# A change to a kernel

A Trainium2 kernel in raw Bass. Each change is traced through the code before it is run; then its result is given, and at the end why.

## The inputs

The reference program's inputs, by name, type and shape:

~~~text
x: float32 [2048, 512]
src: int32 [32768]
dst: int32 [32768]
edge_attr_16: float32 [32768, 16]
edge_attr_64: float32 [32768, 64]
L0_gnn_Wq: float32 [512, 512]
L0_gnn_bq: float32 [512]
L0_gnn_Wk: float32 [512, 512]
L0_gnn_bk: float32 [512]
L0_gnn_Wv: float32 [512, 512]
L0_gnn_bv: float32 [512]
L0_gnn_Wo: float32 [512, 512]
L0_gnn_bo: float32 [512]
L0_gnn_We: float32 [16, 8]
L0_gnn_be: float32 [8]
L0_mix_Wq: float32 [512, 512]
L0_mix_Wk: float32 [512, 512]
L0_mix_Wv: float32 [512, 512]
L0_mix_Wo: float32 [512, 512]
L0_mix_bo: float32 [512]
L0_mix_proj: float32 [266, 64]
L0_ffn_Wq: float32 [512, 512]
L0_ffn_Wgate: float32 [512, 4]
L0_ffn_Wk: float32 [512, 512]
L0_ffn_Wv: float32 [512, 512]
L0_ffn_Wb: float32 [512, 8]
L0_ffn_Wa: float32 [512, 8]
L0_ffn_A_log: float32 [8]
L0_ffn_dt_bias: float32 [8]
L0_ffn_Wg: float32 [512, 512]
L0_ffn_o_norm_weight: float32 [64]
L0_ffn_Wo: float32 [512, 512]
L1_gnn_W_e: float32 [64, 512]
L1_gnn_b_e: float32 [512]
L1_gnn_W1: float32 [512, 1024]
L1_gnn_b1: float32 [1024]
L1_gnn_g1: float32 [1024]
L1_gnn_beta1: float32 [1024]
L1_gnn_W2: float32 [1024, 512]
L1_gnn_b2: float32 [512]
L1_gnn_g2: float32 [512]
L1_gnn_beta2: float32 [512]
L1_gnn_eps: float32 []
L1_mix_W_qkv: float32 [1536, 512]
L1_mix_W_proj: float32 [512, 512]
L1_mix_b_proj: float32 [512]
L1_ffn_gate_weight: float32 [1, 512, 8]
L1_ffn_experts: float32 [8, 512, 512]
~~~

## The kernel

This version passes the check below. Parts that the changes do not touch are left out, as marked.

~~~python
import numpy as np
import concourse.bass as bass
from concourse import mybir
from contextlib import ExitStack
F32 = mybir.dt.float32
I32 = mybir.dt.int32
F32H = mybir.dt.float32r
BF16 = mybir.dt.bfloat16
ALU = mybir.AluOpType
AF = mybir.ActivationFunctionType
AX = mybir.AxisListType
P = 128
N, D = 2048, 512
NT = N // P
KC = D // P
H, HD = 8, 64
HV = HD + 2
G = 64
E = 32768
EC = E // P
NK = 16
HALVES = 2
GW = G // HALVES
TG = 2
EG = EC // TG + NT
# ... lines 26 to 66 left out
    at, n = {}, 0
    for name, a in parts.items():
        at[name] = (n, a.shape[1])
# ... lines 70 to 74 left out
    def up(self, by=1):
        self.total += by
        return self.sem, by
    def at(self, n):
        return self.sem, self.base + n
    def now(self):
        return self.sem, self.base + self.total
class Signals:
    def __init__(self, nc, ctx):
        self.nc, self.ctx, self.idle, self.n = nc, ctx, {"": [], "hw": [], "sw": []}, 0
    def take(self, kind=""):
        if not self.idle[kind]:
            self.n += 1
            self.idle[kind].append(Signal(self.ctx.enter_context(self.nc.semaphore(f"signal_{kind}{self.n}"))))
        return self.idle[kind].pop(0)
    def several(self, n, kind=""):
        return [self.take(kind) for _ in range(n)]
# ... lines 92 to 117 left out
def program(nc, I, const_at, out):
    PE, ACT, DVE, POOL, SP = nc.tensor, nc.scalar, nc.vector, nc.gpsimd, nc.sync
    everyone = (PE, ACT, DVE, POOL, SP)
    ctx = ExitStack()
    with ctx:
        sig = Signals(nc, ctx)
        pairs = [ctx.enter_context(nc.psum_tensor(f"bank{2 * i}", [P, 2, 512], F32)) for i in range(4)]
        bank = [pairs[i // 2][:, i % 2, :] for i in range(8)]
# ... lines 126 to 151 left out
        def tensors(s, stage):
            def sb(name, shape, dt=F32):
                return s.enter_context(nc.sbuf_tensor(f"{stage}_{name}", shape, dt))
# ... lines 155 to 160 left out
        def const(name):
            a, w = const_at[name]
            return C[:, a:a + w]
# ... lines 164 to 168 left out
        for i in range(4):
            SP.dma_start(X[:, 4 * i:4 * i + 4, :], x_tiles[:, 4 * i:4 * i + 4, :]).then_inc(*x_in[i].up(16))
            if i == 0:
                SP.dma_start(C[:, :], I["const"][:, 0:cw]).then_inc(*c_in.up(16))
# ... lines 173 to 183 left out
        sb = tensors(perf, "perf")
# ... lines 185 to 200 left out
        sb = tensors(early, "sort")
# ... lines 202 to 223 left out
        hot, run = (va2[:, i * NK * EC:(i + 1) * NK * EC].rearrange("p (b c) -> p b c", b=NK) for i in range(2))
# ... lines 225 to 253 left out
        def add_offset(first, last):
            part = rec0[:, first:last, 0:H]
            POOL.tensor_tensor(part, part, rep(be[:, :], last - first), ALU.add).then_inc(*offset.up())
# ... lines 257 to 259 left out
        def sync():
# ... lines 261 to 265 left out
            def attributes(i):
                SP.wait_ge(*turned.at(4 * (i - 1)))
# ... lines 268 to 293 left out
        def pool():
# ... lines 295 to 309 left out
            for c in range(FIRST_ROWS):
                if c % 8 == 0:
                    POOL.wait_ge(*added.at(c // 8 + 1))
# ... lines 313 to 316 left out
        def tensor():
            PE.wait_ge(*c_in.at(16))
            def edge_bias(j):
                if j == 0:
                    PE.wait_ge(*we_in.at(16 * 8))
                PE.wait_ge(*copied.at(j + 1))
                if j >= 2:
                    PE.wait_ge(*added.at(j - 1))
# ... lines 325 to 327 left out
            def squares(b):
# ... lines 329 to 333 left out
                a.then_inc(*summed.up())
# ... lines 335 to 350 left out
            for i in range(NF):
# ... lines 352 to 365 left out
                if i >= 1:
                    PE.wait_ge(*copied.at(i))
                PE.transpose(bank[2][:, 0:P], ea[:, i // 4 % 2, 8 * (i % 4):8 * (i % 4) + 8, :].rearrange("p a b -> p (a b)"),
                             ident).then_inc(*turned.up())
# ... lines 370 to 382 left out
        def scalar():
            def edge_bias(j):
                ACT.wait_ge(*biased.at(j + 1))
                ACT.activation(rec0[:, 8 * j:8 * j + 8, 0:H], bank[3 + j % 2][:, 0:64].rearrange("p (a b) -> p a b", b=H),
                               AF.Copy).then_inc(*added.up())
# ... lines 388 to 391 left out
            def gather_sums(b):
                ACT.wait_ge(*summed.at(b + 1))
                ACT.activation(sq[:, 4 * b % SQ, :], bank[5], AF.Copy).then_inc(*gathered.up())
            def set_diagonal(b):
                side, m = b // 4, b % 4
                ACT.wait_ge(*sums_turned.at(b + 1))
                ACT.activation(diag[:, side, :, 2 * m:2 * m + 2].rearrange("p (n k) i -> p n k i", n=4),
                               bank[6].rearrange("p (k n c) -> p n k c", k=4, n=4)[:, :, :, 0:2], AF.Copy,
                               scale=-0.5 * dn * dn).then_inc(*diagonal.up())
            for i in range(NF):
# ... lines 402 to 407 left out
                if i >= SQ:
                    ACT.wait_ge(*summed.at((i - SQ) // 4 + 1))
                    if (i - SQ) % 4 == 0:
                        ACT.wait_ge(*sums_turned.at((i - SQ) // 4 + 1))
                ACT.activation(sq[:, i % SQ, :], bank[i % 2], AF.Square).then_inc(*squared.up())
# ... lines 413 to 416 left out
                ACT.wait_ge(*turned.at(i + 1))
                if i >= 2:
                    ACT.wait_ge(*biased.at(i - 1))
                ACT.activation(eaT[:, i % 2, :], bank[2][:, 0:P], AF.Copy).then_inc(*copied.up())
# ... lines 421 to 525 left out
        sb = tensors(late, "mix")
# ... lines 527 to 564 left out
        def pool():
            POOL.wait_ge(*added.at(NF))
# ... lines 567 to 606 left out
        def tensor():
# ... lines 608 to 619 left out
            PE.wait_ge(*added.at(NF))
# ... lines 621 to 734 left out
        def scalar():
# ... lines 736 to 745 left out
            for n in range(NP):
# ... lines 747 to 750 left out
                for i in range(2):
                    ACT.activation(ex[:, n % 4, i, :], pairs[n % 2][:, i, 0:M], AF.Exp, bias=mk[:, t, 2 * p + i:2 * p + i + 1],
                                   scale=-1.0).then_inc(*exped.up())
            def query_exp(n):
# ... lines 755 to 760 left out
                for i in range(2):
                    ACT.activation(ex[:, n % 4, i, :], pairs[n % 2][:, i, 0:M], AF.Exp, bias=t1[:, n % 4, 1, i:i + 1],
                                   scale=-1.0).then_inc(*q_exped.up())
# ... lines 764 to 876 left out
        PER, SOME = 16, 4
# ... lines 878 to 882 left out
        bias = biased.enter_context(nc.sbuf_tensor("bias", [P, NT, HALVES, H, GW], F32))
# ... lines 884 to 887 left out
        with ExitStack() as s:
            sb = tensors(s, "bias")
            rec = sb("rec", [P, 3, PER, R0])
            hot = sb("hot", [P, 2, PER, P])
# ... lines 892 to 896 left out
            far = sb("far", [P, 2, SOME, P])
            cleared, rec1_set, apart, prepared, picked, by_pool, by_dve, summed, added = signals = sig.several(9)
            rec_in = sig.several(3, "hw")
# ... lines 900 to 902 left out
            def sync():
                for g in range(EB // PER):
                    if g >= 3:
                        SP.wait_ge(*summed.at((g - 2) * PER // TG))
                    SP.dma_start(rec[:, g % 3, :, :], table[:, g * PER:(g + 1) * PER, :]).then_inc(*rec_in[g % 3].up(16))
# ... lines 908 to 913 left out
            def scalar():
                def near(b):
                    g, ks = tiles_of(b)
                    ACT.wait_ge(*apart.at(b + 1))
                    if b * SOME >= 2 * PER:
                        ACT.wait_ge(*summed.at((b * SOME - 2 * PER + SOME) // TG))
                    ACT.activation(hot[:, g % 2, ks, :], far[:, b % 2, :, :], AF.Relu, bias=1.0, scale=-1.0
                                   ).then_inc(*prepared.up())
                for b in range(blocks):
                    g, ks = tiles_of(b)
                    ACT.wait_ge(*rec_in[g % 3].at(16 * (g // 3 + 1)))
                    if b >= 2:
                        ACT.wait_ge(*prepared.at(b - 1))
                    for k in range(SOME):
                        a = ACT.activation(far[:, b % 2, k, :], const("iota"), AF.Square,
                                           bias=rec[:, g % 3, ks.start + k, H:H + 1], scale=-1.0)
                    a.then_inc(*apart.up())
# ... lines 931 to 940 left out
            def multiply(engine, u, signal):
                i = TG * u
                g, k, q = i // PER, i % PER, i % 8
                engine.wait_ge(*picked.at(i // SOME + 1))
                if i >= 8:
                    engine.wait_ge(*summed.at((i - 8) // TG + 1))
# ... lines 947 to 950 left out
            def tensor():
                for u in range(groups):
                    i = TG * u
                    PE.wait_ge(*prepared.at(i // SOME + 1))
                    if by_vector(u):
                        PE.wait_ge(*by_dve.at(u // 5 + 1))
                    else:
                        PE.wait_ge(*by_pool.at(u - u // 5 + 1))
                    if u >= 8:
                        PE.wait_ge(*added.at(u - 7))
# ... lines 961 to 963 left out
                    a.then_inc(*summed.up())
            def vector():
                def pick(b):
                    g, ks = tiles_of(b)
                    DVE.wait_ge(*rec_in[g % 3].at(16 * (g // 3 + 1)))
                    if b * SOME >= 2 * PER:
                        DVE.wait_ge(*summed.at((b * SOME - 2 * PER + SOME) // TG))
                    DVE.tensor_tensor(col[:, g % 2, ks, :], rep(const("iota")[:, 0:GW], SOME), mid(rec[:, g % 3, ks, H + 1], GW),
                                      ALU.is_equal).then_inc(*picked.up())
# ... lines 973 to 976 left out
                for u in range(groups):
# ... lines 978 to 984 left out
                    DVE.wait_ge(*summed.at(u + 1))
                    if u >= 1:
                        DVE.wait_ge(*added.at(u))
                    DVE.tensor_tensor(flat[:, bass.ds(at, W)], flat[:, bass.ds(at, W)], bank[u % 8][:, 0:W],
                                      ALU.add).then_inc(*added.up())
# ... lines 990 to 997 left out
        with ExitStack() as s:
# ... lines 999 to 1048 left out
            def scalar():
# ... lines 1050 to 1058 left out
                def unit(u):
                    g, side, m = unit_of(u)
                    to, offset_, scale = ((qT, bq, HD ** -0.5), (kT, bk, 1.0))[side]
# ... lines 1062 to 1064 left out
                    ACT.activation(to[:, g % 2, m, :], bank[6 + u % 2][:, 0:2 * P], AF.Identity, bias=offset_[:, m:m + 1],
                                   scale=scale).then_inc(*unit_free.up())
                for u in range(8):
                    unit(u)
                for t in range(STEPS):
# ... lines 1070 to 1078 left out
                    if 1 <= t <= NT:
                        ACT.wait_ge(*turned.at(t))
# ... lines 1081 to 1098 left out
            def pool():
# ... lines 1100 to 1108 left out
                def ahead(n):
# ... lines 1110 to 1114 left out
                    if t >= 1 and n % ROWS in (2, 4, 6):
                        POOL.wait_ge(*{2: turned, 4: mixed, 6: projected}[n % ROWS].at(t))
# ... lines 1117 to 1119 left out
            def tensor():
# ... lines 1121 to 1142 left out
                for t in range(STEPS):
# ... lines 1144 to 1159 left out
                    if 1 <= t <= NT:
# ... lines 1161 to 1163 left out
                        a.then_inc(*turned.up())
# ... lines 1165 to 1167 left out
                    if 1 <= t <= NT:
                        PE.wait_ge(*pT_ready.at(t))
                        PE.wait_ge(*v_ready.at(t))
                        if t >= 3:
                            PE.wait_ge(*copied.at(t - 2))
# ... lines 1173 to 1196 left out
            def vector():
# ... lines 1198 to 1219 left out
                for t in range(STEPS):
# ... lines 1221 to 1225 left out
                    if t < NT:
# ... lines 1227 to 1233 left out
                        a.then_inc(*raw.up())
                        DVE.wait_ge(*raw.at(t + 1))
# ... lines 1236 to 1240 left out
                    if t < NT:
# ... lines 1242 to 1248 left out
                        if t >= 2:
                            DVE.wait_ge(*turned.at(t - 1))
# ... lines 1251 to 1257 left out
                    if 2 <= t < NT + 2:
                        u = t - 2
                        DVE.wait_ge(*multiplied.at(u + 1))
                        DVE.tensor_copy(sm[:, u, :], main_bank(u)[:, 0:20]).then_inc(*copied.up())
# ... lines 1262 to 1284 left out
        with ExitStack() as s:
# ... lines 1286 to 1306 left out
            product, active, squared, summed, variance, inverse, halved, scaled, placed = signals = sig.several(9)
            slots_out = sig.several(RING, "sw")
            slotg_out = sig.take("sw")
            def sync():
# ... lines 1311 to 1317 left out
                for t in range(EARLY_GATES):
                    SP.wait_ge(*active.at(3 * NT + t + 1))
                    SP.dma_start(gate_rows[t * P:(t + 1) * P, :], gates[:, t, :]).then_inc(*gates_out.up(16))
            def tensor():
                for n in range(3 * NT):
# ... lines 1323 to 1327 left out
                    if n >= BANKS:
                        PE.wait_ge(*active.at(n - BANKS + 1))
# ... lines 1330 to 1334 left out
                for t in range(EARLY_GATES):
                    n = 3 * NT + t
                    PE.wait_ge(*active.at(n - BANKS + 1))
# ... lines 1338 to 1341 left out
            def scalar():
# ... lines 1343 to 1346 left out
                ACT.activation(gt[:, 0, :, :], sm[:, :, 4:12], AF.Exp, scale=-1.0).then_inc(*beta_e.up())
                ACT.wait_ge(*size.at(1))
                ACT.activation(gt[:, 3, :, :], gt[:, 2, :, :], AF.Exp, scale=-1.0).then_inc(*soft_e.up())
# ... lines 1350 to 1353 left out
                for t in range(NT):
# ... lines 1355 to 1357 left out
                    for k in range(3):
                        n = 3 * t + k
                        ACT.wait_ge(*product.at(n + 1))
                        ACT.activation(rw[:, r, k * D:(k + 1) * D], bank[3 + n % BANKS], AF.Silu).then_inc(*active.up())
                    ACT.wait_ge(*active.at(3 * t + 2))
                    if t >= 2:
                        ACT.wait_ge(*summed.at(t - 1))
                    ACT.activation(sq[:, t % 2, :], rw[:, r, 0:2 * D], AF.Square).then_inc(*squared.up())
                for t in range(EARLY_GATES):
                    n = 3 * NT + t
                    ACT.wait_ge(*product.at(n + 1))
                    ACT.activation(gates[:, t, :], bank[3 + n % BANKS], AF.Silu).then_inc(*active.up())
            def pool():
                def put(t):
                    POOL.wait_ge(*active.at(3 * t + 3))
# ... lines 1373 to 1395 left out
            def sums(t):
                r = t % RING
                DVE.wait_ge(*squared.at(t + 1))
                DVE.tensor_reduce(ss[:, r, :], sq[:, t % 2, :].rearrange("p (h d) -> p h d", d=HD), AX.X,
                                  ALU.add).then_inc(*summed.up())
                DVE.wait_ge(*summed.at(t + 1))
                DVE.tensor_scalar(ss[:, r, :], ss[:, r, :], 1.0, 1e-6, ALU.mult, ALU.add).then_inc(*variance.up())
            def scale(t):
# ... lines 1404 to 1486 left out
        keep = layer.enter_context(nc.sbuf_tensor("keep", [P, 8 * D], F32))
        with ExitStack() as s:
# ... lines 1489 to 1532 left out
            masked, turned, kq_ready, decay_sum, decay_ready, weighed, gram, BA_ready, kd_ready, low_masked = ahead
# ... lines 1534 to 1571 left out
            for q in range(NBT):
# ... lines 1573 to 1575 left out
                for k in range(30, 0, -1):
                    at = 0.75 + (7.3 if q else 3.0) * (31 - k) / 31
                    part = at - int(at)
                    part = part + 0.5 if part < 0.18 else 0.76 + 0.66 * (part - 0.18)
# ... lines 1580 to 1602 left out
            def sync():
                for _, what, n in plan:
                    if what == "load qk":
                        if n >= 3:
                            SP.wait_ge(*turned.at(2 * (n - 3) + 2))
# ... lines 1608 to 1615 left out
                    if what == "B out":
                        SP.wait_ge(*BA_ready.at(2 * n + 2))
                        for b in range(4):
                            part = slice(32 * b, 32 * b + 32)
# ... lines 1620 to 1631 left out
                    if what == "UL in":
# ... lines 1633 to 1638 left out
                        for b in range(4):
                            part = slice(32 * b, 32 * b + 32)
                            SP.dma_start(U[part, at, :, part], block_rows(sol_u, q, tt, b)).then_inc(*ul_in[at].up(16))
# ... lines 1642 to 1650 left out
                    if what == "gate weights":
                        SP.wait_ge(*turned.at(NC))
# ... lines 1653 to 1668 left out
            def pool():
# ... lines 1670 to 1672 left out
                POOL.tensor_copy(after_half[:, :], const("after"))
                POOL.tensor_copy(mask_bits[:, 0, :], ident)
                POOL.tensor_copy(mask_bits[:, 1, :], const("outside")).then_inc(*tables.up())
# ... lines 1676 to 1702 left out
            def scalar():
# ... lines 1704 to 1706 left out
                for _, what, n in plan:
# ... lines 1708 to 1724 left out
                    if what == "kq":
                        ACT.wait_ge(*turned.at(n + 1))
# ... lines 1727 to 1757 left out
                    if what == "T copy":
                        ACT.wait_ge(*T_done.at(n + 1))
                        ACT.activation(U[0:64, t % 2, hs, 64:128], bank[3][0:64, 256:512].rearrange("p (h n) -> p h n", h=HG),
                                       AF.Copy, scale=-1.0).then_inc(*T_ready.up())
                    if what == "w":
# ... lines 1763 to 1765 left out
                        ACT.activation(flat4(w[:, :, :]), MA[:, 256:512], AF.Copy, scale=-1.0).then_inc(*w_ready.up())
            def tensor():
                PE.wait_ge(*rates_in.at(16))
                for i, c in enumerate(("upto", "ones", "after")):
                    PE.matmul(bank[i][:, 0:ST * H], const(c), gt[:, :, H:2 * H], start=True, stop=True).then_inc(*rates.up())
                PE.wait_ge(*factors.at(3))
                for _, what, n in plan:
# ... lines 1773 to 1785 left out
                    if what not in ("turn", "decay", "gram", "Z", "U", "Zb and T", "through", "solve", "sums"):
                        continue
                    if what == "Zb and T":
# ... lines 1789 to 1809 left out
                        continue
# ... lines 1811 to 1813 left out
                    ends = ((slice(0, 64), MA), (slice(64, 128), MB))
                    if what == "turn":
# ... lines 1816 to 1825 left out
                        a.then_inc(*turned.up())
# ... lines 1827 to 1839 left out
                    if what == "gram":
# ... lines 1841 to 1845 left out
                        for i in range(2):
                            for e, half in enumerate((slice(0, 64), slice(64, 128))):
# ... lines 1848 to 1908 left out
            def vector():
# ... lines 1910 to 1914 left out
                for _, what, n in plan:
# ... lines 1916 to 1936 left out
                    if what not in ("BA", "r", "state", "o"):
                        continue
# ... lines 1939 to 1997 left out
        with ExitStack() as s:
# ... lines 1999 to 2014 left out
            (first_part, mixed, squared, summed, variance, inverse, weighed, gated, ready, o_turned, oT_ready, projected,
             ended) = merged = sig.several(13)
            (stats, aggregated, variance2, inverse2, normed, shifted, begun, turned, moved, eps_set) = of_norm = sig.several(10)
            zeroed, k_done, v_done, k_ready, v_ready, kv_sum, kv_ready = of_sums = sig.several(7)
            plan = []
            for t in range(NT):
                for what, at in (("gather", -2.5), ("weigh", -0.9), ("mix", 0.0), ("square", 0.1), ("reduce", 0.22), ("pow", 0.3),
                                 ("scale", 0.45), ("turn", 0.7), ("oT", 0.8), ("project", 1.0), ("add", 1.32), ("stats", 1.34),
                                 ("pow 2", 1.4), ("norm", 1.6), ("shift", 1.7), ("store", 1.8), ("begin", 1.85), ("turn 2", 2.02),
                                 ("xnT", 2.1), ("K", 2.3), ("k", 2.55), ("V", 2.6), ("v", 2.9), ("kv", 3.3)):
                    plan.append((t + at, what, t))
# ... lines 2026 to 2028 left out
            def sync():
# ... lines 2030 to 2038 left out
                for _, what, t in plan:
# ... lines 2040 to 2042 left out
                    if what == "scale" and t == NT - 1:
# ... lines 2044 to 2048 left out
                    if what == "gather" and 4 <= t < NT - LATE_GATES:
# ... lines 2050 to 2054 left out
            def pool():
                for _, what, t in plan:
                    q = t % 4
                    if what == "gather":
# ... lines 2059 to 2091 left out
            def tensor():
# ... lines 2093 to 2097 left out
                for _, what, t in plan:
                    q = t % 4
                    if what == "turn":
# ... lines 2101 to 2116 left out
                    if what == "turn 2":
# ... lines 2118 to 2124 left out
                        a.then_inc(*turned.up())
# ... lines 2126 to 2145 left out
            def scalar():
# ... lines 2147 to 2153 left out
                for _, what, t in plan:
                    q = t % 4
                    if what == "square":
                        ACT.wait_ge(*mixed.at(t + 1))
                        ACT.activation(ab[:, q, 1, :], ab[:, q, 0, :], AF.Square).then_inc(*squared.up())
# ... lines 2159 to 2165 left out
                    if what == "begin":
# ... lines 2167 to 2169 left out
                        ACT.activation(acc[:, t, :], xn[:, t % 2, :], AF.Copy, scale=epsr[:, 0:1]).then_inc(*begun.up())
                    if what == "xnT":
                        ACT.wait_ge(*turned.at(t + 1))
# ... lines 2173 to 2182 left out
            def vector():
                DVE.wait_ge(*eps_in.at(16))
                DVE.tensor_scalar(epsr[:, :], epsr[:, :], 1.0, None, ALU.add).then_inc(*eps_set.up())
                for _, what, t in plan:
# ... lines 2187 to 2194 left out
                    if what == "reduce":
                        DVE.wait_ge(*squared.at(t + 1))
                        DVE.tensor_reduce(ss[:, q, :], ab[:, q, 1, :].rearrange("p (h d) -> p h d", d=HD), AX.X,
                                          ALU.add).then_inc(*summed.up())
                        DVE.wait_ge(*summed.at(t + 1))
# ... lines 2200 to 2202 left out
                    if what == "scale":
# ... lines 2204 to 2218 left out
                    if what == "norm":
                        DVE.wait_ge(*inverse2.at(t + 1))
                        if t >= 2:
                            DVE.wait_ge(*turned.at(t - 1))
# ... lines 2223 to 2233 left out
                for p_ in range(KC):
                    for j in range(2):
                        half, at = slice(j * HD, (j + 1) * HD), (p_ % 2 * 2 + j) * HV
# ... lines 2237 to 2244 left out
        rec = keep[:, 0:3 * PER * R1].rearrange("p (a k w) -> p a k w", a=3, k=PER)
        table = sorted_edge.rearrange("(p n) w -> p n w", p=P)
        rec_in = sig.several(3, "hw")
        with ExitStack() as s:
# ... lines 2249 to 2253 left out
            rec2 = sb("rec", [P, RB, R1])
            sc_edge, attr_in = sig.several(CB, "sw"), sig.several(CB, "hw")
            extra_in, blanked = of_edges = sig.several(2)
            (offset, q_done, q_ready, product, plus, inverse, normed, o_turned, oT_ready, projected,
             ended) = signals = sig.several(11)
            plan = []
            for i in range(NT):
                plan.append((i - 8 if i < 4 else i - 3.75, "Q", i))
                plan.append((i - 7.5 if i < 4 else i - 3.4, "q", i))
            for t in range(NT):
                for what, at in (("product", 0.0), ("o", 0.25), ("turn", 1.1), ("oT", 1.2), ("project", 1.5), ("add", 1.95)):
                    plan.append((t + at, what, t))
            plan.sort(key=lambda x: x[0])
            def sync():
# ... lines 2268 to 2277 left out
                for g in range(3):
                    SP.dma_start(rec[:, g, :, :], table[:, g * PER:(g + 1) * PER, :]).then_inc(*rec_in[g].up(16))
# ... lines 2280 to 2292 left out
            def tensor():
                PE.wait_ge(*late_in.at(32))
                for _, what, t in plan:
# ... lines 2296 to 2312 left out
                    if what == "turn":
# ... lines 2314 to 2348 left out
                        DVE.wait_ge(*inverse.at(t + 1))
                        if t >= 2:
                            DVE.wait_ge(*o_turned.at(t - 1))
                        DVE.tensor_tensor(o[:, t % 2, :].rearrange("p (a h d) -> p a h d", a=2, h=4), sums[:, :, :, 0:HD],
                                          r3.unsqueeze(3).broadcast_to([P, 2, 4, HD]), ALU.mult).then_inc(*normed.up())
                    if what == "add":
                        DVE.wait_ge(*projected.at(t + 1))
                        DVE.wait_ge(*offset.at(t + 1))
                        DVE.tensor_tensor(X[:, t, :], X[:, t, :], bank[7], ALU.add).then_inc(*ended.up())
            sync()
            pool()
            tensor()
            scalar()
            vector()
            meet(everyone, ("", signals + of_edges), ("hw", [late_in, bo_in] + attr_in), ("sw", sc_edge))
        layer.close()
        w1 = conv_layer.enter_context(nc.sbuf_tensor("mlp_w1", [P, KC, 2 * D], F32))
        w2 = keep[:, :].rearrange("p (c n) -> p c n", c=2 * KC)
        vec = conv_layer.enter_context(nc.sbuf_tensor("mlp_vec", [P, 6, 2 * KC], F32))
        wg = conv_layer.enter_context(nc.sbuf_tensor("wg3", [P, KC, FE], F32))
        w1_in, w2_in, vec_in, wg_in = sig.several(4, "hw")
        with ExitStack() as s:
            sb = tensors(s, "conv")
            we = sb("we", [P, D])
            HALF = PER // 2
            hot = sb("hot", [P, 2, PER, P], F32H)
            src = sb("src", [P, 4, 2, D])
# ... lines 2376 to 2399 stand in the diff
                    SP.dma_start(we[64 * j:64 * j + 64, :], I["L1_gnn_W_e"]).then_inc(*we_in.up(16))
# ... lines 2401 to 2407 stand in the diff
                    if g == 4:
                        SP.dma_start(w1[:, :, :], rows(I["L1_gnn_W1"])).then_inc(*w1_in.up(16))
                        with nc.allow_non_contiguous_dma(reason="small columns"):
                            for i, (n, w) in enumerate((("b1", 8), ("g1", 8), ("beta1", 8), ("b2", 4), ("g2", 4), ("beta2", 4))):
                                SP.dma_start(vec[:, i, 0:w], I["L1_gnn_" + n].rearrange("(c p) -> p c", p=P)).then_inc(*vec_in.up(16))
                        SP.dma_start(wg[:, :, :], rows(I["L1_ffn_gate_weight"][0])).then_inc(*wg_in.up(16))
            def pool():
                for _, what, n in plan:
                    if what == "gather":
                        g, k = n // HALF, 2 * (n % HALF)
                        POOL.wait_ge(*rec_in[g % 3].at(16 * (g // 3 + 1)))
                        if n >= 4:
                            POOL.wait_ge(*raw.at(n - 3))
                        for j in range(2):
                            POOL.indirect_dma_start(
                                out=src[:, n % 4, j, :], out_offset=None, in_=xn_rows,
                                in_offset=bass.IndirectOffsetOnAxis(ap=rec[:, g % 3, k + j, 65:66].bitcast(I32), axis=0)
                            ).then_inc(*src_in[n % 4].up(16))
# ... lines 2426 to 2432 stand in the diff
                        PE.wait_ge(*packed.at(g + 1))
                        if n >= 3:
                            PE.wait_ge(*raw.at(n - 2))
                        PE.transpose(bank[2 + 2 * q][:, 0:P], att[:, g % 2, k // 2, :], ident).then_inc(*turned.up())
                    if what == "edge":
                        PE.wait_ge(*copied.at(n + 1))
                        for j in range(2):
                            half = slice(64 * j, 64 * j + 64)
                            a = PE.matmul(bank[2 + 2 * q + j][:, :], eT[half, q, :], we[half, :], start=True, stop=True)
# ... lines 2442 to 2448 stand in the diff
                            for j in range(2):
                                a = PE.matmul(bank[n % 2][:, :], hot[:, g % 2, k + j, :].bitcast(F32), msg[:, q, j, :],
                                              start=j == 0, stop=j == 1)
# ... lines 2452 to 2465 stand in the diff
                        if n >= 2:
                            ACT.wait_ge(*turned.at((n - 1) * HALF))
                        ACT.activation(att[:, n % 2, :, :].rearrange("p h (j w) -> p (h j) w", j=2), rec[:, n % 3, :, 0:64],
                                       AF.Copy).then_inc(*packed.up())
                    if what == "eT":
                        ACT.wait_ge(*turned.at(n + 1))
                        if n >= 3:
                            ACT.wait_ge(*edge_part.at(n - 2))
                        ACT.activation(eT[:, q, :], bank[2 + 2 * q][:, 0:P], AF.Copy).then_inc(*copied.up())
                    if what == "relu":
                        ACT.wait_ge(*raw.at(n + 1))
# ... lines 2477 to 2487 stand in the diff
                        g, ks = i // PER, slice(i % PER, i % PER + SOME)
                        DVE.wait_ge(*rec_in[g % 3].at(16 * (g // 3 + 1)))
# ... lines 2490 to 2496 stand in the diff
                        if n >= 3:
                            DVE.wait_ge(*summed.at(n - 2))
# ... lines 2499 to 2507 stand in the diff
                            _, starts = nc.values_load_multi_w_load_instructions(
                                bucket[0:1, 1, n:n + 4], engines=(mybir.EngineType.DVE,), min_val=0, max_val=(NT - 1) * D,
                                skip_runtime_bounds_check_because="the sort has bounded them")
                        at = starts[n % 4]
                        DVE.wait_ge(*summed.at(n + 1))
                        if n >= 1:
                            DVE.wait_ge(*added.at(n))
                        DVE.tensor_tensor(flat[:, bass.ds(at, D)], flat[:, bass.ds(at, D)], bank[n % 2][:, :],
                                          ALU.add).then_inc(*added.up())
            sync()
            pool()
            tensor()
            scalar()
            vector()
            meet(everyone, ("", signals), ("hw", [we_in] + rec_in), ("sw", src_in))
        layer = conv_layer
        NB = N // 512
        mlp = ExitStack()
        sb = tensors(mlp, "mlp")
        hT = sb("hT", [P, KC, N])
        h1 = sb("h1", [P, 2 * KC, N])
        outs = (2 * KC, KC)
        st = [sb(f"st{i}", [P, outs[i], NB, 6]) for i in range(2)]
        mv = [sb(f"mv{i}", [P, outs[i], 2]) for i in range(2)]
        turned, by_act, by_dve, back, ended = moves = sig.several(5)
        product, biased, stats, aggregated, variance, inverse, own, factors, activated = layers = [sig.several(2) for _ in range(9)]
# ... lines 2534 to 2547 left out
        def weights(x):
            if x < 4:
                for sign in (by_act, by_dve):
# ... lines 2551 to 2572 left out
        def columns(nb):
            return slice(nb * 512, (nb + 1) * 512)
        def moved(t):
            return (by_act, by_dve)[t % 2].at(t // 2 + 1)
        def tensor():
            def turn(nb):
                for t in range(4 * nb, 4 * nb + 4):
# ... lines 2580 to 2583 left out
                    a.then_inc(*turned.up())
            turn(0)
            turn(1)
            PE.wait_ge(*w1_in.at(16))
            for i in range(2 * KC * NB):
# ... lines 2589 to 2598 left out
                if i + 2 < NB:
                    turn(i + 2)
# ... lines 2601 to 2664 left out
        def scalar():
            for t in range(0, NT, 2):
                ACT.wait_ge(*turned.at(t + 1))
                ACT.activation(hT[:, :, t * P:(t + 1) * P], bank[4 + t % 4].rearrange("p (c n) -> p c n", c=KC),
                               AF.Copy).then_inc(*by_act.up())
            ACT.wait_ge(*vec_in.at(96))
            for i in range(2):
                def activate(m, part=slice(0, N)):
                    ACT.wait_ge(*factors[i].at(m + 1))
                    ACT.activation(dst[i][:, m, part], dst[i][:, m, part], AF.Silu, bias=mv[i][:, m, 0:1],
                                   scale=mv[i][:, m, 1:2]).then_inc(*activated[i].up())
                for n in range(outs[i] * NB):
                    m, nb = n // NB, n % NB
                    ACT.wait_ge(*product[i].at(n + 1))
                    ACT.activation(dst[i][:, m, columns(nb)], bank[4 * i + n % 4], AF.Identity,
                                   bias=vec[:, 3 * i, m:m + 1]).then_inc(*biased[i].up())
# ... lines 2681 to 2696 left out
        def vector():
            for t in range(1, NT, 2):
                DVE.wait_ge(*turned.at(t + 1))
                DVE.tensor_copy(hT[:, :, t * P:(t + 1) * P], bank[4 + t % 4].rearrange("p (c n) -> p c n", c=KC)
                                ).then_inc(*by_dve.up())
# ... lines 2702 to 2706 left out
            for i in range(2):
                v = 3 * i
                for n in range(outs[i] * NB):
# ... lines 2710 to 2715 left out
                    if nb < NB - 1:
                        continue
# ... lines 2718 to 2762 left out
        with ExitStack() as s:
# ... lines 2764 to 2777 left out
            (own, by_partition, over_all, equals, counted_equals, chosen, counted, marked, weighed, told, numbered,
             cleared) = signals = sig.several(12)
# ... lines 2780 to 2782 left out
            turned, xT_ready, product, ye_ready = of_experts = sig.several(4)
            def pool():
# ... lines 2785 to 2790 left out
                def bring(t):
                    if t >= 4:
                        POOL.wait_ge(*turned.at(t - 3))
# ... lines 2794 to 2808 left out
            def tensor():
# ... lines 2810 to 2825 left out
                def turn(t):
# ... lines 2827 to 2831 left out
                    a.then_inc(*turned.up())
                turn(0)
                turn(1)
                for t in range(NT):
# ... lines 2836 to 2844 left out
                    if t + 2 < NT:
                        turn(t + 2)
            def scalar():
                ACT.wait_ge(*xn_kept.now())
                for t in range(NT):
                    ACT.wait_ge(*turned.at(t + 1))
# ... lines 2851 to 2859 left out
            def vector():
# ... lines 2861 to 2869 left out
                for i in range(ROUNDS):
                    now, after = held[:, i % 2, :, :], held[:, (i + 1) % 2, 0, :]
                    k = ROUNDS - 1 - i
                    digits = const("digits")[:, 3 * k:3 * k + 3].unsqueeze(2).broadcast_to([P, 3, FE])
# ... lines 2874 to 2886 left out
                DVE.tensor_tensor(V["win"], V["g"], mid(least, NT), ALU.is_equal).then_inc(*equals.up())
# ... lines 2888 to 2912 left out
                step(DVE.tensor_tensor(hot_hi[:, :, :], rep(const("iota")[:, 0:NT], NT), mid(hi_f[:, :], NT), ALU.is_equal))
                DVE.tensor_tensor(found[:, :, 0, :], hot_hi[:, :, :], mid(const("number"), NT), ALU.mult)
                DVE.tensor_tensor(found[:, :, 1, :], hot_hi[:, :, :], mid(w_of[:, :], NT), ALU.mult).then_inc(*weighed.up())
                for i in range(4):
                    DVE.tensor_tensor(hot_lo[:, 4 * i:4 * i + 4, :], rep(const("iota"), 4), mid(lo_f[:, 4 * i:4 * i + 4], P),
                                      ALU.is_equal).then_inc(*marked.up())
# ... lines 2919 to 2934 left out
            meet(everyone, ("", signals + of_experts), ("hw", ew_in + [x_kept, x_out, xn_kept]), ("sw", xe_in + ye_out))
        mlp.close()
        layer.close()
def kernel(**inputs):
# ... lines 2939 to 2943 left out
    for name, a in list(inputs.items()) + [("const", table), ("L0_mix_projT", np.asarray(inputs["L0_mix_proj"]).T),
# ... lines 2945 to 2956 left out
~~~

## The check

Each version is built for the chip and then run in the instruction-level simulator with its race detector on. The run must end, and the outputs must be finite and agree with the reference within bounds. A version can fail by a data race, a semaphore race, a deadlock, NaN or inf, wrong values, a read of memory that it has not written, or a refusal by the build. The simulator fills memory that was never written with NaN and refuses most reads of bytes that still belong to an earlier tile.

## Change 1, to the kernel above

~~~diff
--- before.py
+++ after.py
@@ -2376,24 +2376,38 @@
             msg = sb("msg", [P, 3, 2, D])
             high, low = (sb(n, [P, 2, 2, D], F32H) for n in ("high", "low"))
             eT = sb("eT", [P, 3, P])
+            far = sb("far", [P, 2, SOME, P])
             att = sb("att", [P, 2, HALF, P])
             flat = acc[:, :, :].rearrange("p t d -> p (t d)")
             we_in = sig.take("hw")
             src_in = sig.several(4, "sw")
-            packed, prepared, turned, copied, edge_part, raw, active, lowered, summed, added = signals = sig.several(10)
+            (packed, by_act, by_dve, apart, turned, copied, edge_part, raw, active, lowered, summed,
+             added) = signals = sig.several(12)
+            USED = (E - 1 + NT * (TG * P - 1)) // (TG * P)
+            EVERY = 3
             def in_halves(n):
-                return n % 4 == 1
+                return n % EVERY == 1
+            def on_scalar(b):
+                return b % 2 == 0
+            def scalars(b):
+                return sum(on_scalar(x) for x in range(b))
+            def hot_ready(b):
+                return by_act.at(scalars(b) + 1) if on_scalar(b) else by_dve.at(b - scalars(b) + 1)
             plan = []
-            for n in range(EG):
-                for what, at in (("gather", -3.9), ("turn", -3.05), ("eT", -2.9), ("edge", -2.15), ("raw", -1.8), ("relu", -1.25),
+            for n in range(USED):
+                for what, at in (("gather", -3.9), ("turn", -3.5), ("eT", -3.4), ("edge", -2.15), ("raw", -1.8), ("relu", -1.25),
                                  ("sum", 0.0), ("add", 0.6)):
                     plan.append((n + at, what, n))
                 if in_halves(n):
                     plan.append((n - 0.7, "low", n))
-                if n % 2 == 0:
+                if n % 2 == 0 and not on_scalar(n // 2):
                     plan.append((n - 2.2, "hot", n // 2))
+                if n % 2 == 0 and on_scalar(n // 2):
+                    plan.append((n - 3.9, "far", (n // 2, 0)))
+                    plan.append((n - 2.9, "far", (n // 2, 1)))
+                    plan.append((n - 2.1, "near", n // 2))
                 if n % HALF == 0:
-                    plan.append((n - 3.0, "pack", n // HALF))
+                    plan.append((n - 4.0, "pack", n // HALF))
             plan.sort(key=lambda x: x[0])
             def sync():
                 for j in range(2):
@@ -2401,7 +2415,9 @@
                 for g in range(3, EG // HALF):
                     n = (g - 2) * HALF
                     SP.wait_ge(*packed.at(g - 2))
-                    SP.wait_ge(*prepared.at(2 * n // SOME))
+                    b = 2 * n // SOME
+                    SP.wait_ge(*by_act.at(scalars(b)))
+                    SP.wait_ge(*by_dve.at(b - scalars(b)))
                     for q in range(4):
                         SP.wait_ge(*src_in[q].at(32 * len(range(q, n, 4))))
                     SP.dma_start(rec[:, g % 3, :, :], table[:, g * PER:(g + 1) * PER, :]).then_inc(*rec_in[g % 3].up(16))
@@ -2426,7 +2442,7 @@
             def tensor():
                 PE.wait_ge(*we_in.at(32))
                 for _, what, n in plan:
-                    if what in ("hot", "pack"):
+                    if what in ("hot", "far", "near", "pack"):
                         continue
                     g, k, q = n // HALF, 2 * (n % HALF), n % 3
                     if what == "turn":
@@ -2442,7 +2458,7 @@
                         a.then_inc(*edge_part.up())
                     if what == "sum":
                         PE.wait_ge(*active.at(n + 1))
-                        PE.wait_ge(*prepared.at(2 * n // SOME + 1))
+                        PE.wait_ge(*hot_ready(n // 2))
                         if n >= 2:
                             PE.wait_ge(*added.at(n - 1))
                         if not in_halves(n):
@@ -2452,14 +2468,37 @@
                             a.then_inc(*summed.up())
                             continue
                         for j in range(2):
-                            PE.matmul(bank[n % 2][:, :], hot[:, g % 2, k + j, :], high[:, n // 4 % 2, j, :], start=j == 0, stop=False)
-                        PE.wait_ge(*lowered.at(n // 4 + 1))
+                            PE.matmul(bank[n % 2][:, :], hot[:, g % 2, k + j, :], high[:, n // EVERY % 2, j, :], start=j == 0,
+                                      stop=False)
+                        PE.wait_ge(*lowered.at(n // EVERY + 1))
                         for j in range(2):
-                            a = PE.matmul(bank[n % 2][:, :], hot[:, g % 2, k + j, :], low[:, n // 4 % 2, j, :], start=False,
+                            a = PE.matmul(bank[n % 2][:, :], hot[:, g % 2, k + j, :], low[:, n // EVERY % 2, j, :], start=False,
                                           stop=j == 1)
                         a.then_inc(*summed.up())
             def scalar():
                 for _, what, n in plan:
+                    if what == "far":
+                        b, part = n
+                        i = SOME * b
+                        g = i // PER
+                        if part == 0:
+                            ACT.wait_ge(*rec_in[g % 3].at(16 * (g // 3 + 1)))
+                            if scalars(b) >= 2:
+                                ACT.wait_ge(*by_act.at(scalars(b) - 1))
+                        for k in range(2 * part, 2 * part + 2):
+                            a = ACT.activation(far[:, scalars(b) % 2, k, :], const("iota"), AF.Square,
+                                               bias=rec[:, g % 3, i % PER + k, 64:65], scale=-1.0)
+                        a.then_inc(*apart.up())
+                        continue
+                    if what == "near":
+                        i = SOME * n
+                        g, ks = i // PER, slice(i % PER, i % PER + SOME)
+                        ACT.wait_ge(*apart.at(2 * scalars(n) + 2))
+                        if i >= 2 * PER:
+                            ACT.wait_ge(*summed.at((i - 2 * PER + SOME) // 2))
+                        ACT.activation(hot[:, g % 2, ks, :], far[:, scalars(n) % 2, :, :], AF.Relu, bias=1.0, scale=-1.0
+                                       ).then_inc(*by_act.up())
+                        continue
                     q = n % 3
                     if what == "pack":
                         ACT.wait_ge(*rec_in[n % 3].at(16 * (n // 3 + 1)))
@@ -2477,11 +2516,13 @@
                         if not in_halves(n):
                             ACT.activation(msg[:, q, :, :], msg[:, q, :, :], AF.Relu).then_inc(*active.up())
                             continue
-                        if n >= 8:
-                            ACT.wait_ge(*summed.at(n - 7))
-                        ACT.activation(high[:, n // 4 % 2, :, :], msg[:, q, :, :], AF.Relu).then_inc(*active.up())
+                        if n >= 2 * EVERY:
+                            ACT.wait_ge(*summed.at(n - 2 * EVERY + 1))
+                        ACT.activation(high[:, n // EVERY % 2, :, :], msg[:, q, :, :], AF.Relu).then_inc(*active.up())
             def vector():
                 for _, what, n in plan:
+                    if what in ("far", "near"):
+                        continue
                     q = n % 3
                     if what == "hot":
                         i = SOME * n
@@ -2490,7 +2531,7 @@
                         if i >= 2 * PER:
                             DVE.wait_ge(*summed.at((i - 2 * PER + SOME) // 2))
                         DVE.tensor_tensor(hot[:, g % 2, ks, :], rep(const("iota"), SOME), mid(rec[:, g % 3, ks, 64], P),
-                                          ALU.is_equal).then_inc(*prepared.up())
+                                          ALU.is_equal).then_inc(*by_dve.up())
                     if what == "raw":
                         DVE.wait_ge(*edge_part.at(n + 1))
                         DVE.wait_ge(*src_in[n % 4].at(32 * (n // 4 + 1)))
@@ -2499,9 +2540,10 @@
                         DVE.tensor_tensor(msg[:, q, :, :], pairs[1 + q][:, :, :], src[:, n % 4, :, :], ALU.add).then_inc(*raw.up())
                     if what == "low":
                         DVE.wait_ge(*active.at(n + 1))
-                        if n >= 8:
-                            DVE.wait_ge(*summed.at(n - 7))
-                        DVE.scalar_tensor_tensor(low[:, n // 4 % 2, :, :], msg[:, q, :, :], 0.0, high[:, n // 4 % 2, :, :].bitcast(F32),
+                        if n >= 2 * EVERY:
+                            DVE.wait_ge(*summed.at(n - 2 * EVERY + 1))
+                        DVE.scalar_tensor_tensor(low[:, n // EVERY % 2, :, :], msg[:, q, :, :], 0.0,
+                                                 high[:, n // EVERY % 2, :, :].bitcast(F32),
                                                  ALU.max, ALU.subtract).then_inc(*lowered.up())
                     if what == "add":
                         if n % 4 == 0:
~~~

### Trace

1. The diff, in order.
   - Buffers: new `far` [P,2,4,P] F32, 4096 B per partition.
   - Semaphores: `prepared` is split into `by_act` and `by_dve`, and `apart` is new. Twelve names meet `sig.several(12)`.
   - Counts: `USED` replaces `EG` in the plan, and `EVERY = 3` replaces 4.
   - Plan: `turn`, `eT` and `pack` come earlier. "hot" stays for odd blocks; even blocks get "far" in two parts, then "near".
   - SP: waits on both new counts before a `rec` slot is refilled.
   - PE: skips "far" and "near", waits `hot_ready(n // 2)`, and indexes `high`/`low` by `n // EVERY`.
   - ACT: builds even blocks of `hot` through `far`, and the `high` ring wait changes.
   - DVE: skips "far"/"near", signals `by_dve`, and its `low` ring wait changes.

2. Is a group with real edges dropped? EG = 256/2 + 16 = 144. USED = (32767 + 16·255)//256 = 36847//256 = 143, so group 143 is no longer processed. If sixteen buckets are each padded to 256 rows, the groups needed are at most (32768 + 4080)/256 = 143.9, hence 143 (groups 0 to 142). The sort that lays them out is left out. EG = EC//TG + NT fits this padding, and the bound is tight in the right direction. The last `values_load` at n = 140 still reads 140 to 143, as before.

3. Block signals. `scalars(b)` counts even blocks below b: 0,1,1,2 for b = 0..3. Block 0 needs `by_act` 1, block 1 needs `by_dve` 1−1+1 = 1, block 2 `by_act` 2, block 3 `by_dve` 3−2+1 = 2. Block 70 needs `by_act` 36 and block 71 `by_dve` 71−36+1 = 36. Even blocks 0..70 make 36 increments and odd blocks 1..71 make 36. The last block comes from n = 142, which is below 143.

4. `far` ring: can part 0 overwrite what "near" still reads? Block 4 has s = 2, slot 0, and waits `by_act.at(1)`, near(0). Block 70 has s = 35, slot 1, and waits `by_act.at(34)`, near of s = 33, the same slot. Part 1 follows part 0 on ACT, whose queue is strict FIFO. Its writes therefore come after the wait already passed.

5. Does "near" see all four columns of `far`? Each part increments `apart` once, on its second activation. near(0) waits 2, near(2) waits 4, near(70) waits 72. The bias stage uses the same form, four activations with `a.then_inc(*apart.up())`. In-order execution on ACT puts the unmarked activation ahead of the marked one, and the wait stands between writer and reader.

6. Values. Square gives (rec − iota)², Relu gives max(0, 1 − that): 1 for equal integers and 0 otherwise, the same as `is_equal`. A blank marker of −1 or 128 and above gives 0. The marker itself is not printed; only one whose square overflows would leave an inf in `far`. The output goes to an F32H tile, as ACT already does for `high`. `bias=1.0` and a [P,1] bias from `rec` are forms the bias stage builds. Zero and one are exact in any rounding.

7. `hot` ring. near at i = 32 (block 8) waits `summed.at(2)`, groups 0 and 1, which read tiles 0..3. Block 70: i = 280 waits `summed.at(126)`; tiles 248..251 belong to groups 124 and 125. The odd blocks on DVE keep the same formula and write disjoint `ks`.

8. `rec` refill. For g = 3: n = 8, b = 4, so SP waits `by_act` 2 and `by_dve` 2, blocks 0 to 3, which are all the tiles of group 0 of `rec`. near increments only after waiting on `apart`, so the far reads of `rec` are finished as well. For g = 17: n = 120, b = 60, 30 and 30. Gathers and `packed` keep their waits. far waits `rec_in[g % 3].at(16 * (g // 3 + 1))` before its first read, and the next refill of that slot cannot start until near is done, so no stray increment meets that wait.

9. Halves ring. n = 1,4,7 give slots 0,1,0. At n = 7 ACT waits `summed.at(2)`, group 1. At n = 142, slot 47%2 = 1, ACT waits `summed.at(137)`, group 136, also slot 1. DVE `low` waits the same. PE waits `lowered.at(n // EVERY + 1)`: 1, 2, 3, …, 48, matching n = 1, 4, …, 142. n = 4 needs no wait because slot 1 is fresh. `msg` slot q is rewritten only after `summed.at(n - 2)`, which is behind `lowered`.

10. Deadlock from the moved keys? Take each wait against the key of its source.
   - turn n−3.5 needs pack at 8g−4.0, and raw(n−3) at n−4.8.
   - eT n−3.4 needs turn n−3.5 and edge(n−3) at n−5.15.
   - edge n−2.15 needs eT.
   - raw n−1.8 needs edge, gather n−3.9 and sum(n−3).
   - relu needs raw, and low n−0.7 needs relu n−1.25.
   - sum n needs near n−2.1 or hot n−2.2, low, and add(n−2) at n−1.4.
   - pack(g) needs turn 8(g−1)−1 at 8g−12.5.
   - far(b) n−3.9 needs near(b−4), eight groups back.
   - near needs sum(2b−15).
   - A refill needs pack(g−3) and blocks whose latest key is 8g−20.2, below 8g−4.0, where it is first awaited.
   
   Every wait points to a smaller key and each queue is sorted by key, so no cycle forms.

11. PSUM and `att` with the earlier turn. turn writes bank 2+2q only after raw(n−3) has read it; edge overwrites it after `copied`. `att[:, n % 2]` is rewritten after `turned.at((n - 1) * HALF)`, all turns of group n−2. The banks are unchanged.

12. Tuple hazards. "far" carries (b, part). PE and DVE `continue` before arithmetic on n, ACT handles "far" before `q = n % 3`, and POOL touches n only for "gather".

13. Space. conv's locals: `we` 2048, `hot` 16384, `src` 16384, `msg` 12288, `high`+`low` 16384, `eT` 1536, `att` 8192, `far` 4096, in all 77312 B. The mlp stage puts `hT` and `h1`, 32768 + 65536 = 98304 B, over the same retained tensors, so `far` fits. All of `signals` goes to `meet`.

14. Weighing. No fault appears in the printed lines. The riskiest new access is the far read of `rec` against the SP refill, closed by `SP.wait_ge(*by_act.at(scalars(b)))` together with near's wait on `apart`. What remains open is the unseen bucket layout behind USED and the blank marker. The forecast is a pass.

Verdict before the run: it passes the check (chance of passing: 90 in 100).

### Result

The version passed the check. It also gave the right result on a Trainium2 chip.

## Why change 1 passed

A near version deadlocked:

~~~text
DeadlockException: Deadlock detected!
simulate(): machine quiescent with 35 timeline(s) still parked — deadlock:
  core 0 I-27379: parked on SemWait { wait: SyncWait { sync_type: semaphore, id: 150, ant_name: Some("signal_51"), wait_mode: sem_ge_imm, wait_value: Some(145), wait_reg: None }, receive_overhead_ns: 0 }
  core 0 I-27534: parked on SemWait { wait: SyncWait { sync_type: semaphore, id: 157, ant_name: Some("signal_58"), wait_mode: sem_ge_imm, wait_value: Some(82), wait_reg: None }, receive_overhead_ns: 8 }
[cut]
~~~

From that version to this one:

~~~diff
--- before.py
+++ after.py
@@ -2408,5 +2408,5 @@
                     plan.append((n - 2.1, "near", n // 2))
                 if n % HALF == 0:
-                    plan.append((n - 3.0, "pack", n // HALF))
+                    plan.append((n - 4.0, "pack", n // HALF))
             plan.sort(key=lambda x: x[0])
             def sync():
~~~

The fragile place is the queue order on ACT at the start of each `rec` group. The change moves `turn` to n − 3.5 and `eT` to n − 3.4. For n = 8g, PE's turn waits `packed.at(g + 1)`, and ACT's `eT` waits `turned.at(n + 1)`. ACT itself issues the pack, so pack must stand before that `eT` in ACT's list.

`plan.append((n - 4.0, "pack", n // HALF))` puts it there: at g = 0 pack has key −4.0, turn −3.5 and eT −3.4. Pack's own wait, `turned.at((n - 1) * HALF)`, looks back to the turn at 8g − 12.5, so it closes no loop.

The near version differs only in `n - 3.0`. Its pack(0) at −3.0 stands behind eT(0) at −3.4. ACT waits for the turn, PE waits for the pack, and the pack is never reached. The message shows a quiescent machine with 35 timelines parked. Its `signal_51` at 145 and `signal_58` at 82 include each signal's base, and the message gives instructions only by number, so tying them to this pair or to its followers is only likely. The deciding rule comes from the code's sorted `plan` and ACT's in-order queue, which the Trainium skill's TensorE and PSUM pages give as strict FIFO.

The trace in hindsight. The forecast was right. Step 10 decided it: "turn n−3.5 needs pack at 8g−4.0" is the ordering that the near version breaks. Step 14 ranks the `rec` refill as the riskiest access; the near run shows that pack's place before `eT` was the thin margin, 0.6 in the sort key on ACT.

Step 2 rested on the unseen sort, and step 6 on an unprinted blank marker. The correct output in the simulator and on the chip settles both for the tested inputs. Other bucket sizes were not run; step 2's bound of 143 covers them only if each bucket is padded to 256 rows.

To carry over. When sort keys in a software-pipelined plan move a consumer earlier, list every producer it waits for, across engines, and check that none stands behind a dependent wait on the same in-order queue, starting with the first trip.
